# A change to a kernel

A Trainium2 kernel in raw Bass. Each change is traced through the code before it is run; then its result is given, and at the end why.

## The inputs

The reference program's inputs, by name, type and shape:

~~~text
r_item_his: int32 [512, 256]
r_seq_lens: int32 [512]
L0_rec_embedding: float32 [125000, 64]
L0_rec_gate_kernel: float32 [192, 256]
L0_rec_gate_bias: float32 [256]
L0_rec_cand_kernel: float32 [192, 128]
L0_rec_cand_bias: float32 [128]
~~~

## The kernel

This version passes the check below.

~~~python
import concourse.bass as bass
from concourse import mybir
from contextlib import ExitStack
F32 = mybir.dt.float32
F32R = mybir.dt.float32r
BF16 = mybir.dt.bfloat16
I32 = mybir.dt.int32
ALU = mybir.AluOpType
ACT = mybir.ActivationFunctionType
AX = mybir.AxisListType
P = 128
LANES = 2
HALF_STEPS = 2
QUAD_STEPS = 2 * HALF_STEPS
COLS = HALF_STEPS * LANES * P
HOLD = 2.0 ** 100
def gru_kernel(nc, item_his, seq_lens, embedding, gate_kernel, gate_bias, cand_kernel, cand_bias, out):
    B, T = item_his.shape
    N_ITEMS, D = embedding.shape
    H = cand_bias.shape[0]
    GROUPS = B // P
    assert GROUPS == 4 and H == P and 2 * D == P
    STEPS = 2 * T + 2 * QUAD_STEPS
    MASK_BLOCKS = -(-STEPS // P)
    REC = T + 2
    MAX_QUADS = 2 * T // QUAD_STEPS
    sorted_dram = nc.dram_tensor("sorted_dram", [B, REC], I32, kind="Internal").ap()
    ended_dram = nc.dram_tensor("ended_dram", [MASK_BLOCKS * P, LANES * P], BF16, kind="Internal").ap()
    ctx = ExitStack()
    with ctx:
        def sb(name, shape, dt):
            return ctx.enter_context(nc.sbuf_tensor(name, shape, dt))
        def pb(name):
            return ctx.enter_context(nc.psum_tensor(name, [P, COLS], F32))
        def sem(name):
            return ctx.enter_context(nc.semaphore(name))
        len_row_i = sb("len_row_i", [P, B], I32)
        key_row = sb("key_row", [P, B], F32)
        number_row = sb("number_row", [P, B], F32)
        records = sb("records", [P, GROUPS, REC], I32)
        wrap = sb("wrap", [P, GROUPS, T], F32)
        number_col = sb("number_col", [P, GROUPS], F32)
        key_col = sb("key_col", [P, GROUPS], F32)
        above = sb("above", [P, B], F32)
        rank_f = sb("rank_f", [P, GROUPS], F32)
        rank_i = sb("rank_i", [P, GROUPS], I32)
        ranked = sb("ranked", [P, GROUPS, REC], I32)
        items = sb("items", [P, STEPS, LANES], I32)
        len_f = sb("len_f", [P, GROUPS], F32)
        diag = sb("diag", [P, GROUPS, P], F32)
        ones = sb("ones", [P, P], F32)
        ident = sb("ident", [P, P], F32)
        longest = sb("longest", [P, GROUPS], F32)
        quads_i = sb("quads_i", [P, GROUPS], I32)
        quads_s = sb("quads_s", [P, GROUPS], I32)
        quads_f = sb("quads_f", [P, GROUPS], F32)
        lane_quads = sb("lane_quads", [P, LANES], F32)
        counts = sb("counts", [P, 4], I32)
        turn_f = sb("turn_f", [P, LANES], F32)
        first_len = sb("first_len", [P, LANES, P], F32)
        second_end = sb("second_end", [P, LANES, P], F32)
        turn_row = sb("turn_row", [P, LANES, P], F32)
        step_col = sb("step_col", [P, MASK_BLOCKS], F32)
        in_first = sb("in_first", [P, LANES, P], F32)
        in_second = sb("in_second", [P, LANES, P], F32)
        past_turn = sb("past_turn", [P, LANES, P], F32)
        ended = sb("ended", [P, MASK_BLOCKS, LANES * P], BF16)
        w_x = sb("w_x", [P, 3 * H], F32)
        w_x_hi = sb("w_x_hi", [P, 3 * H], F32R)
        w_x_lo = sb("w_x_lo", [P, 3 * H], F32R)
        w_h = sb("w_h", [P, 3 * H], F32)
        bias_row = sb("bias_row", [1, 3 * H], F32)
        bias_rest = sb("bias_rest", [1, 2, 3 * H], F32)
        bias_part = sb("bias_part", [1, 4, 3 * H], BF16)
        bias_w = sb("bias_w", [4, 3 * H], BF16)
        item_now = [sb(f"item_now{j}", [P, 4], I32) for j in range(2)]
        x_raw = [sb(f"x_raw{j}", [P, 4, D], F32) for j in range(2)]
        x_split = [sb(f"x_split{j}", [P, 4, 2, D], F32) for j in range(2)]
        x_parts = [sb(f"x_parts{j}", [P, COLS], F32R) for j in range(2)]
        aux = [sb(f"aux{j}", [4, COLS], BF16) for j in range(2)]
        h = [sb(f"h{l}", [P, P], F32) for l in range(LANES)]
        r_gate = [sb(f"r_gate{l}", [P, P], F32) for l in range(LANES)]
        u_gate = [sb(f"u_gate{l}", [P, P], F32) for l in range(LANES)]
        rh = [sb(f"rh{l}", [P, P], F32) for l in range(LANES)]
        fresh = [sb(f"fresh{l}", [P, P], F32) for l in range(LANES)]
        kept = [sb(f"kept{l}", [P, P], F32) for l in range(LANES)]
        cand = [sb(f"cand{l}", [P, P], F32) for l in range(LANES)]
        first_final = [sb(f"first_final{l}", [P, P], F32) for l in range(LANES)]
        final_rows = sb("final_rows", [P, GROUPS, H], F32)
        RC = [[pb(f"RC{l}{j}") for j in range(2)] for l in range(LANES)]
        U = [pb(f"U{l}") for l in range(LANES)]
        xT = [pb(f"xT{j}") for j in range(2)]
        s_in_len = sem("in_len")
        s_in_his = sem("in_his")
        s_in_w = sem("in_w")
        s_in_bias = sem("in_bias")
        s_bias_rows = sem("bias_rows")
        s_const = sem("const")
        s_pool = sem("pool_chain")
        s_dve = sem("dve_chain")
        s_weights = sem("weights_ready")
        s_rank = sem("rank_ready")
        s_scattered = sem("scattered")
        s_ranked = sem("ranked_landed")
        s_diag = sem("diag_ready")
        s_lens = sem("lens_spread")
        s_counts = sem("counts_ready")
        s_items = sem("items_ready")
        s_ended = sem("ended_ready")
        s_ended_out = sem("ended_stored")
        s_aux = sem("aux_ready")
        s_item_now = sem("item_now_ready")
        s_item_seen = sem("item_now_seen")
        s_x = [sem(f"x_landed{j}") for j in range(2)]
        s_end = [sem(f"ended_landed{j}") for j in range(2)]
        s_xT = sem("xT_ready")
        s_hi = sem("hi_ready")
        s_lo = sem("lo_ready")
        s_parts = sem("x_parts_ready")
        s_xu = sem("x_update_done")
        s_h = [sem(f"h_ready{l}") for l in range(LANES)]
        s_rpre = [sem(f"r_pre{l}") for l in range(LANES)]
        s_upre = [sem(f"u_pre{l}") for l in range(LANES)]
        s_cpre = [sem(f"c_pre{l}") for l in range(LANES)]
        s_r = [sem(f"r_gate{l}") for l in range(LANES)]
        s_u = [sem(f"u_gate{l}") for l in range(LANES)]
        s_c = [sem(f"c_ready{l}") for l in range(LANES)]
        s_rh = [sem(f"rh_ready{l}") for l in range(LANES)]
        s_blend = [sem(f"blend_ready{l}") for l in range(LANES)]
        s_final = sem("final_transposed")
        s_rows = sem("final_rows_ready")
        s_out = sem("out_stored")
        s_loads_over = sem("loads_over")
        block = ctx.enter_context(nc.Block())
        def pair(lane):
            return slice(lane * HALF_STEPS * P, (lane + 1) * HALF_STEPS * P)
        def r_col(step):
            return slice(step * P, (step + 1) * P)
        def c_col(step):
            return r_col(HALF_STEPS + step)
        def quads(eng):
            eng.wait_ge(s_counts, 1)
            return eng.value_load(counts[0:1, 2:3], min_val=1, max_val=MAX_QUADS)
        @block.sync
        def _(sp):
            lens_1 = seq_lens.rearrange("(o b) -> o b", o=1)
            sp.dma_start(len_row_i[:, :], lens_1.to_broadcast([P, B])).then_inc(s_in_len, 16)
            sp.dma_start(records[:, :, T], seq_lens.rearrange("(p g) -> p g", g=GROUPS),
                         allow_slow_non_contiguous=True).then_inc(s_in_len, 16)
            sp.dma_start(records[:, :, 0:T], item_his.rearrange("(p g) t -> p g t", g=GROUPS)).then_inc(s_in_his, 16)
            for half in range(2):
                rows = slice(half * D, half * D + D)
                sp.dma_start(w_x[rows, 0:2 * H], gate_kernel[0:D, :]).then_inc(s_in_w, 16)
                sp.dma_start(w_x[rows, 2 * H:3 * H], cand_kernel[0:D, :]).then_inc(s_in_w, 16)
            sp.dma_start(w_h[:, 0:2 * H], gate_kernel[D:D + H, :]).then_inc(s_in_w, 16)
            sp.dma_start(w_h[:, 2 * H:3 * H], cand_kernel[D:D + H, :]).then_inc(s_in_w, 16)
            sp.dma_start(bias_row[:, 0:2 * H], gate_bias.rearrange("(o b) -> o b", o=1)).then_inc(s_in_bias, 16)
            sp.dma_start(bias_row[:, 2 * H:3 * H], cand_bias.rearrange("(o b) -> o b", o=1)).then_inc(s_in_bias, 16)
            sp.wait_ge(s_weights, 2)
            for row in range(4):
                sp.dma_start(bias_w[row:row + 1, :], bias_part[0:1, row, :]).then_inc(s_bias_rows, 16)
            sp.wait_ge(s_scattered, 16 * GROUPS)
            sp.dma_start(ranked[:, :, :], sorted_dram.rearrange("(g p) c -> p g c", p=P)).then_inc(s_ranked, 16)
            for blk in range(MASK_BLOCKS):
                sp.wait_ge(s_ended, blk + 1)
                sp.dma_start(ended_dram[blk * P:(blk + 1) * P, :], ended[:, blk, :]).then_inc(s_ended_out, 16)
            sp.wait_ge(s_ended_out, 16 * MASK_BLOCKS)
            n = quads(sp)
            def load_ended(j, first_step):
                for l in range(LANES):
                    rows = ended_dram[bass.ds(first_step, HALF_STEPS), l * P:(l + 1) * P]
                    sp.dma_start(aux[j][3:4, pair(l)].rearrange("o (s b) -> o s b", b=P),
                                 rows.unsqueeze(0)).then_inc(s_end[j], 16)
            sp.wait_ge(s_aux, 1)
            load_ended(0, 0)
            load_ended(1, HALF_STEPS)
            with sp.Fori(0, n) as q:
                for j in range(2):
                    sp.wait_ge(s_xu, 2 * q + j + 1)
                    load_ended(j, q * QUAD_STEPS + QUAD_STEPS + j * HALF_STEPS)
            sp.wait_ge(s_end[0], 32 * n + 32)
            sp.wait_ge(s_end[1], 32 * n + 32)
            sp.sem_inc(s_loads_over, 1)
        @block.gpsimd
        def _(pool):
            nc.gpsimd.iota(number_row[:, :], pattern=[[1, B]], base=0, channel_multiplier=0,
                           allow_small_or_imprecise_dtypes=True).then_inc(s_const, 1)
            nc.gpsimd.iota(number_col[:, :], pattern=[[1, GROUPS]], base=0, channel_multiplier=GROUPS,
                           allow_small_or_imprecise_dtypes=True).then_inc(s_const, 1)
            nc.gpsimd.iota(records[:, :, T + 1], pattern=[[1, GROUPS]], base=0,
                           channel_multiplier=GROUPS).then_inc(s_const, 1)
            nc.gpsimd.memset(ident[:, :], 0.0).then_inc(s_pool, 1)
            pool.wait_ge(s_pool, 1)
            nc.gpsimd.affine_select(out=ident[:, :], in_=ident[:, :], compare_op=ALU.not_equal, fill=1.0,
                                    base=0, pattern=[[-1, P]], channel_multiplier=1).then_inc(s_const, 1)
            nc.gpsimd.memset(ones[:, :], 1.0).then_inc(s_const, 1)
            nc.gpsimd.iota(step_col[:, :], pattern=[[P, MASK_BLOCKS]], base=0, channel_multiplier=1,
                           allow_small_or_imprecise_dtypes=True).then_inc(s_const, 1)
            for j in range(2):
                last = nc.gpsimd.memset(aux[j][:, :], 1.0)
            last.then_inc(s_aux, 1)
            pool.wait_ge(s_rank, 1)
            for g in range(GROUPS):
                pool.indirect_dma_start(sorted_dram[:, :], bass.IndirectOffsetOnAxis(rank_i[:, g:g + 1], 0),
                                        records[:, g, :], None).then_inc(s_scattered, 16)
            pool.wait_ge(s_items, 1)
            n = quads(pool)
            def gather(j, k, first_step):
                now = nc.gpsimd.tensor_copy(item_now[j][:, :].rearrange("p (l s) -> p s l", l=LANES),
                                            items[:, bass.ds(first_step, HALF_STEPS), :])
                now.then_inc(s_item_now, 1)
                pool.wait_ge(s_item_now, k + 1)
                pool.sem_inc(s_item_seen, 1)
                for c in range(4):
                    pool.indirect_dma_start(x_raw[j][:, c, :], None, embedding[:, :],
                                            bass.IndirectOffsetOnAxis(item_now[j][:, c:c + 1], 0)).then_inc(s_x[j], 16)
            gather(0, 0, 0)
            gather(1, 1, HALF_STEPS)
            pool.wait_ge(s_lo, 1)
            gather(0, 2, 2 * HALF_STEPS)
            with pool.Fori(0, n) as q:
                for j in range(2):
                    pool.wait_ge(s_lo, 2 * q + j + 2)
                    gather(1 - j, 2 * q + j + 3, q * QUAD_STEPS + (j + 3) * HALF_STEPS)
            for g in range(GROUPS):
                pool.wait_ge(s_rows, g + 1)
                pool.indirect_dma_start(out[:, :], bass.IndirectOffsetOnAxis(ranked[:, g, T + 1:T + 2], 0),
                                        final_rows[:, g, :], None).then_inc(s_out, 16)
            pool.wait_ge(s_out, 16 * GROUPS)
        @block.tensor
        def _(pe):
            pe.wait_ge(s_diag, GROUPS)
            for g in range(GROUPS):
                last = nc.tensor.matmul(xT[1][:, g * P:(g + 1) * P], ones[:, :], diag[:, g, :], start=True, stop=True)
            last.then_inc(s_lens, 1)
            pe.wait_ge(s_bias_rows, 64)
            pe.wait_ge(s_weights, 1)
            n = quads(pe)
            def transposes(j, k):
                pe.wait_ge(s_lo, k + 1)
                for c in range(4):
                    rows = x_split[j][:, c, :, :].rearrange("b t d -> b (t d)")
                    last = nc.tensor.transpose(xT[j][:, c * P:(c + 1) * P], rows, ident[:, :])
                last.then_inc(s_xT, 1)
            def x_side(out_cols, gate, lane, j, start):
                w = slice(gate * H, (gate + 1) * H)
                nc.tensor.matmul(out_cols, w_x_hi[:, w], x_parts[j][:, pair(lane)], start=start, stop=False,
                                 skip_group_check=True)
                nc.tensor.matmul(out_cols, w_x_lo[:, w], x_parts[j][:, pair(lane)], start=False, stop=False,
                                 skip_group_check=True)
                return nc.tensor.matmul(out_cols, bias_w[:, w], aux[j][:, pair(lane)], start=False, stop=False,
                                        skip_group_check=True)
            def x_reset(j, lane):
                return x_side(RC[lane][j][:, 0:HALF_STEPS * P], 0, lane, j, True)
            def x_candidate(j, lane):
                return x_side(RC[lane][j][:, HALF_STEPS * P:], 2, lane, j, False)
            def x_update(j, lane):
                return x_side(U[lane][:, 0:HALF_STEPS * P], 1, lane, j, True)
            def x_wait(j, k, ended_landed):
                pe.wait_ge(s_parts, k + 1)
                pe.wait_ge(s_end[j], ended_landed)
            def recur(out_cols, gate, operand):
                w = slice(gate * H, (gate + 1) * H)
                return nc.tensor.matmul(out_cols, w_h[:, w], operand, start=False, stop=True, skip_group_check=True)
            def reset(j, step, lane, s):
                pe.wait_ge(s_h[lane], s + 1)
                recur(RC[lane][j][:, r_col(step)], 0, h[lane][:, :]).then_inc(s_rpre[lane], 1)
            def update(step, lane):
                recur(U[lane][:, r_col(step)], 1, h[lane][:, :]).then_inc(s_upre[lane], 1)
            def candidate(j, step, lane, s):
                pe.wait_ge(s_rh[lane], s + 1)
                recur(RC[lane][j][:, c_col(step)], 2, rh[lane][:, :]).then_inc(s_cpre[lane], 1)
            transposes(0, 0)
            transposes(1, 1)
            x_wait(0, 0, 32)
            for l in range(LANES):
                x_reset(0, l)
                x_candidate(0, l)
            with pe.Fori(0, n) as q:
                for j in range(2):
                    i = 1 - j
                    k = 2 * q + j
                    s = q * QUAD_STEPS + j * HALF_STEPS
                    reset(j, 0, 0, s)
                    reset(j, 0, 1, s)
                    x_update(j, 0)
                    update(0, 0)
                    x_update(j, 1).then_inc(s_xu, 1)
                    update(0, 1)
                    candidate(j, 0, 0, s)
                    candidate(j, 0, 1, s)
                    transposes(j, k + 2)
                    x_wait(i, k + 1, (q + j + 1) * 32)
                    x_reset(i, 0)
                    reset(j, 1, 0, s + 1)
                    reset(j, 1, 1, s + 1)
                    update(1, 0)
                    update(1, 1)
                    x_candidate(i, 0)
                    candidate(j, 1, 0, s + 1)
                    candidate(j, 1, 1, s + 1)
                    x_reset(i, 1)
                    x_candidate(i, 1)
            for l in range(LANES):
                pe.wait_ge(s_h[l], n * QUAD_STEPS + 1)
            for g, state in enumerate((first_final[0], first_final[1], h[1], h[0])):
                nc.tensor.transpose(xT[1][:, g * P:(g + 1) * P], state[:, :], ident[:, :]).then_inc(s_final, 1)
        @block.scalar
        def _(act):
            def high_part(j, k, landed, transposed):
                act.wait_ge(s_x[j], landed)
                act.wait_ge(s_xT, transposed)
                nc.scalar.copy(x_split[j][:, :, 0, :].bitcast(F32R), x_raw[j][:, :, :]).then_inc(s_hi, 1)
            def reset(j, step, lane, s):
                act.wait_ge(s_rpre[lane], s + 1)
                nc.scalar.activation(r_gate[lane][:, :], RC[lane][j][:, r_col(step)], ACT.Sigmoid).then_inc(s_r[lane], 1)
            def update(step, lane, s):
                act.wait_ge(s_upre[lane], s + 1)
                nc.scalar.activation(u_gate[lane][:, :], U[lane][:, r_col(step)], ACT.Sigmoid).then_inc(s_u[lane], 1)
            def candidate(j, step, lane, s):
                act.wait_ge(s_cpre[lane], s + 1)
                nc.scalar.activation(cand[lane][:, :], RC[lane][j][:, c_col(step)], ACT.Tanh).then_inc(s_c[lane], 1)
            n = quads(act)
            high_part(0, 0, 64, 0)
            high_part(1, 1, 64, 0)
            high_part(0, 2, 128, 1)
            with act.Fori(0, n) as q:
                for j in range(2):
                    s = q * QUAD_STEPS + j * HALF_STEPS
                    for step in range(HALF_STEPS):
                        reset(j, step, 0, s + step)
                        reset(j, step, 1, s + step)
                        update(step, 0, s + step)
                        update(step, 1, s + step)
                        if step == 0:
                            high_part(1 - j, 2 * q + j + 3, (q + j + 2) * 64, 2 * q + j + 2)
                        candidate(j, step, 0, s + step)
                        candidate(j, step, 1, s + step)
        @block.vector
        def _(dve):
            chain = [0]
            def link(ins):
                chain[0] += 1
                ins.then_inc(s_dve, 1)
                dve.wait_ge(s_dve, chain[0])
            dve.wait_ge(s_in_len, 32)
            dve.wait_ge(s_const, 3)
            top = float(T)
            for g_len, g_num, key in ((len_row_i[:, :], number_row[:, :], key_row[:, :]),
                                      (records[:, :, T], number_col[:, :], key_col[:, :])):
                link(nc.vector.tensor_scalar(key, g_len, top, 0.0, ALU.min, ALU.max))
                if g_len.shape[1] == GROUPS:
                    link(nc.vector.tensor_copy(records[:, :, T], key))
                link(nc.vector.scalar_tensor_tensor(key, key, float(B), g_num, ALU.mult, ALU.subtract))
            for g in range(GROUPS):
                link(nc.vector.tensor_scalar(above[:, :], key_row[:, :], key_col[:, g:g + 1], None, ALU.is_gt,
                                             ALU.add, accum_out=rank_f[:, g:g + 1]))
            link(nc.vector.tensor_copy(rank_i[:, :], rank_f[:, :]))
            dve.wait_ge(s_in_his, 16)
            his = records[:, :, 0:T]
            link(nc.vector.tensor_scalar(wrap[:, :, :], his, 0.0, float(N_ITEMS), ALU.is_lt, ALU.mult))
            link(nc.vector.tensor_tensor(wrap[:, :, :], wrap[:, :, :], his, ALU.add))
            link(nc.vector.tensor_scalar(his, wrap[:, :, :], 0.0, float(N_ITEMS - 1), ALU.max, ALU.min))
            nc.vector.memset(items[:, :, :].rearrange("p s l -> p (s l)"), 0).then_inc(s_rank, 1)
            dve.wait_ge(s_rank, 1)
            dve.wait_ge(s_in_w, 96)
            link(nc.vector.tensor_copy(w_x_hi[:, :], w_x[:, :]))
            nc.vector.tensor_tensor(w_x_lo[:, :], w_x[:, :], w_x_hi[:, :].bitcast(F32),
                                    ALU.subtract).then_inc(s_weights, 1)
            dve.wait_ge(s_in_bias, 32)
            link(nc.vector.memset(bias_part[0:1, 3, :], 0.0))
            link(nc.vector.memset(bias_part[0:1, 3, H:2 * H], HOLD))
            link(nc.vector.tensor_copy(bias_part[0:1, 0, :], bias_row[:, :]))
            link(nc.vector.tensor_tensor(bias_rest[:, 0, :], bias_row[:, :], bias_part[0:1, 0, :], ALU.subtract))
            link(nc.vector.tensor_copy(bias_part[0:1, 1, :], bias_rest[:, 0, :]))
            link(nc.vector.tensor_tensor(bias_rest[:, 1, :], bias_rest[:, 0, :], bias_part[0:1, 1, :], ALU.subtract))
            nc.vector.tensor_copy(bias_part[0:1, 2, :], bias_rest[:, 1, :]).then_inc(s_weights, 1)
            dve.wait_ge(s_ranked, 16)
            dve.wait_ge(s_const, 6)
            link(nc.vector.tensor_copy(len_f[:, :], ranked[:, :, T]))
            for g in range(GROUPS):
                nc.vector.tensor_scalar(diag[:, g, :], ident[:, :], len_f[:, g:g + 1], None,
                                        ALU.mult).then_inc(s_diag, 1)
            dve.wait_ge(s_lens, 1)
            lens = xT[1][:, :].rearrange("p (g b) -> p g b", g=GROUPS)
            link(nc.vector.reduce_max(longest[:, :], lens, AX.X))
            link(nc.vector.tensor_scalar(quads_i[:, :], longest[:, :], float(QUAD_STEPS - 1), None, ALU.add))
            link(nc.vector.tensor_scalar(quads_s[:, :], quads_i[:, :], QUAD_STEPS.bit_length() - 1, None,
                                         ALU.logical_shift_right))
            link(nc.vector.tensor_scalar(quads_f[:, :], quads_s[:, :], 1.0, None, ALU.max))
            for l in range(LANES):
                link(nc.vector.tensor_tensor(lane_quads[:, l:l + 1], quads_f[:, l:l + 1],
                                             quads_f[:, GROUPS - 1 - l:GROUPS - l], ALU.add))
            link(nc.vector.tensor_copy(counts[:, 0:2], quads_f[:, 0:2]))
            nc.vector.tensor_tensor(counts[:, 2:3], lane_quads[:, 0:1], lane_quads[:, 1:2], ALU.max).then_inc(s_counts, 1)
            dve.wait_ge(s_counts, 1)
            n_first = [dve.value_load(counts[0:1, l:l + 1], min_val=1, max_val=T // QUAD_STEPS) for l in range(LANES)]
            n = quads(dve)
            for l in range(LANES):
                link(nc.vector.tensor_copy(items[:, 0:T, l], ranked[:, l, 0:T]))
                last = nc.vector.tensor_copy(items[:, bass.ds(n_first[l] * QUAD_STEPS, T), l], ranked[:, GROUPS - 1 - l, 0:T])
                link(last)
            link(nc.vector.tensor_scalar(turn_f[:, :], quads_f[:, 0:LANES], float(QUAD_STEPS), None, ALU.mult))
            nc.vector.memset(h[0][:, :], 0.0).then_inc(s_items, 1)
            for l in range(LANES):
                link(nc.vector.tensor_copy(first_len[:, l, :], lens[:, l, :]))
                link(nc.vector.tensor_scalar(turn_row[:, l, :], ones[:, :], turn_f[:, l:l + 1], None, ALU.mult))
                link(nc.vector.tensor_tensor(second_end[:, l, :], lens[:, GROUPS - 1 - l, :], turn_row[:, l, :], ALU.add))
            for blk in range(MASK_BLOCKS):
                now = step_col[:, blk:blk + 1]
                link(nc.vector.tensor_scalar(in_first[:, :, :], first_len[:, :, :], now, None, ALU.is_gt))
                link(nc.vector.tensor_scalar(in_second[:, :, :], second_end[:, :, :], now, None, ALU.is_gt))
                link(nc.vector.tensor_scalar(past_turn[:, :, :], turn_row[:, :, :], now, None, ALU.is_le))
                link(nc.vector.tensor_tensor(in_second[:, :, :], in_second[:, :, :], past_turn[:, :, :], ALU.mult))
                link(nc.vector.tensor_tensor(in_first[:, :, :], in_first[:, :, :], in_second[:, :, :], ALU.add))
                nc.vector.tensor_scalar(ended[:, blk, :].rearrange("p (l b) -> p l b", l=LANES), in_first[:, :, :],
                                        0.5, None, ALU.is_lt).then_inc(s_ended, 1)
                dve.wait_ge(s_ended, blk + 1)
            dve.wait_ge(s_items, 1)
            nc.vector.memset(h[1][:, :], 0.0).then_inc(s_h[1], 1)
            dve.sem_inc(s_h[0], 1)
            def low_part(j, k):
                dve.wait_ge(s_hi, k + 1)
                nc.vector.tensor_tensor(x_split[j][:, :, 1, :], x_raw[j][:, :, :], x_split[j][:, :, 0, :],
                                        ALU.subtract).then_inc(s_lo, 1)
            def operand(j, k):
                dve.wait_ge(s_xT, k + 1)
                nc.vector.tensor_copy(x_parts[j][:, :], xT[j][:, :]).then_inc(s_parts, 1)
            def reset(lane, s):
                dve.wait_ge(s_r[lane], s + 1)
                nc.vector.tensor_tensor(rh[lane][:, :], r_gate[lane][:, :], h[lane][:, :],
                                        ALU.mult).then_inc(s_rh[lane], 1)
            def keep(lane, s):
                dve.wait_ge(s_u[lane], s + 1)
                nc.vector.tensor_tensor(kept[lane][:, :], u_gate[lane][:, :], h[lane][:, :],
                                        ALU.mult).then_inc(s_blend[lane], 1)
            def blend(lane, s):
                dve.wait_ge(s_c[lane], s + 1)
                nc.vector.scalar_tensor_tensor(fresh[lane][:, :], u_gate[lane][:, :], 1.0, cand[lane][:, :],
                                               ALU.subtract, ALU.mult).then_inc(s_blend[lane], 1)
                dve.wait_ge(s_blend[lane], 2 * s + 2)
            def new_state(to, lane):
                return nc.vector.tensor_tensor(to[:, :], kept[lane][:, :], fresh[lane][:, :], ALU.subtract)
            low_part(0, 0)
            low_part(1, 1)
            low_part(0, 2)
            operand(0, 0)
            operand(1, 1)
            with dve.Fori(0, n) as q:
                for j in range(2):
                    s = q * QUAD_STEPS + j * HALF_STEPS
                    for step in range(HALF_STEPS):
                        reset(0, s + step)
                        reset(1, s + step)
                        keep(0, s + step)
                        keep(1, s + step)
                        if step == 0:
                            low_part(1 - j, 2 * q + j + 3)
                        else:
                            operand(j, 2 * q + j + 2)
                        for lane in range(LANES):
                            blend(lane, s + step)
                            if j == 1 and step == HALF_STEPS - 1:
                                with dve.If(q == n_first[lane] - 1):
                                    new_state(first_final[lane], lane)
                                    nc.vector.memset(h[lane][:, :], 0.0).then_inc(s_h[lane], 1)
                                with dve.Else():
                                    new_state(h[lane], lane).then_inc(s_h[lane], 1)
                            else:
                                new_state(h[lane], lane).then_inc(s_h[lane], 1)
            dve.wait_ge(s_final, GROUPS)
            for g in range(GROUPS):
                nc.vector.tensor_copy(final_rows[:, g, :], xT[1][:, g * P:(g + 1) * P]).then_inc(s_rows, 1)
_INS = ["r_item_his", "r_seq_lens", "L0_rec_embedding", "L0_rec_gate_kernel", "L0_rec_gate_bias",
        "L0_rec_cand_kernel", "L0_rec_cand_bias"]
def kernel(**inputs):
    import numpy as _np
    import concourse.bacc as _bacc
    from concourse import mybir as _mybir
    from concourse.bass_utils import run_bass_kernel_spmd as _run
    nc = _bacc.Bacc("TRN2", target_bir_lowering=False, num_devices=1)
    arrays, args = {}, []
    for name in _INS:
        a = _np.ascontiguousarray(inputs[name])
        arrays[f"in_{name}_dram"] = a
        args.append(nc.dram_tensor(f"in_{name}_dram", a.shape, _mybir.dt.from_np(a.dtype), kind="ExternalInput").ap())
    shape = (inputs["r_item_his"].shape[0], inputs["L0_rec_cand_bias"].shape[0])
    args.append(nc.dram_tensor("out_0_dram", shape, _mybir.dt.float32, kind="ExternalOutput").ap())
    gru_kernel(nc, *args)
    r = _run(nc, [arrays], core_ids=[0])
    return r.results[0]["out_0_dram"]
~~~

## The check

Each version is built for the chip and then run in the instruction-level simulator with its race detector on. The run must end, and the outputs must be finite and agree with the reference within bounds. A version can fail by a data race, a semaphore race, a deadlock, NaN or inf, wrong values, a read of memory that it has not written, or a refusal by the build. The simulator fills memory that was never written with NaN and refuses most reads of bytes that still belong to an earlier tile.

## Change 1, to the kernel above

~~~diff
--- before.py
+++ after.py
@@ -129,6 +129,7 @@
         s_blend = [sem(f"blend_ready{l}") for l in range(LANES)]
         s_final = sem("final_transposed")
         s_rows = sem("final_rows_ready")
+        s_act = sem("act_table")
         s_out = sem("out_stored")
         s_loads_over = sem("loads_over")
         block = ctx.enter_context(nc.Block())
@@ -257,7 +258,7 @@
             def x_update(j, lane):
                 return x_side(U[lane][:, 0:HALF_STEPS * P], 1, lane, j, True)
             def x_wait(j, k, ended_landed):
-                pe.wait_ge(s_parts, k + 1)
+                pe.wait_ge(s_parts, LANES * k + LANES)
                 pe.wait_ge(s_end[j], ended_landed)
             def recur(out_cols, gate, operand):
                 w = slice(gate * H, (gate + 1) * H)
@@ -282,25 +283,25 @@
                     k = 2 * q + j
                     s = q * QUAD_STEPS + j * HALF_STEPS
                     reset(j, 0, 0, s)
-                    reset(j, 0, 1, s)
                     x_update(j, 0)
                     update(0, 0)
+                    transposes(j, k + 2)
+                    candidate(j, 0, 0, s)
+                    reset(j, 0, 1, s)
                     x_update(j, 1).then_inc(s_xu, 1)
                     update(0, 1)
-                    candidate(j, 0, 0, s)
-                    candidate(j, 0, 1, s)
-                    transposes(j, k + 2)
                     x_wait(i, k + 1, (q + j + 1) * 32)
                     x_reset(i, 0)
+                    candidate(j, 0, 1, s)
                     reset(j, 1, 0, s + 1)
+                    update(1, 0)
+                    x_candidate(i, 0)
+                    x_reset(i, 1)
+                    candidate(j, 1, 0, s + 1)
                     reset(j, 1, 1, s + 1)
-                    update(1, 0)
                     update(1, 1)
-                    x_candidate(i, 0)
-                    candidate(j, 1, 0, s + 1)
+                    x_candidate(i, 1)
                     candidate(j, 1, 1, s + 1)
-                    x_reset(i, 1)
-                    x_candidate(i, 1)
             for l in range(LANES):
                 pe.wait_ge(s_h[l], n * QUAD_STEPS + 1)
             for g, state in enumerate((first_final[0], first_final[1], h[1], h[0])):
@@ -311,6 +312,9 @@
                 act.wait_ge(s_x[j], landed)
                 act.wait_ge(s_xT, transposed)
                 nc.scalar.copy(x_split[j][:, :, 0, :].bitcast(F32R), x_raw[j][:, :, :]).then_inc(s_hi, 1)
+            def operand(j, lane, k):
+                act.wait_ge(s_xT, k + 1)
+                nc.scalar.copy(x_parts[j][:, pair(lane)], xT[j][:, pair(lane)]).then_inc(s_parts, 1)
             def reset(j, step, lane, s):
                 act.wait_ge(s_rpre[lane], s + 1)
                 nc.scalar.activation(r_gate[lane][:, :], RC[lane][j][:, r_col(step)], ACT.Sigmoid).then_inc(s_r[lane], 1)
@@ -320,22 +324,27 @@
             def candidate(j, step, lane, s):
                 act.wait_ge(s_cpre[lane], s + 1)
                 nc.scalar.activation(cand[lane][:, :], RC[lane][j][:, c_col(step)], ACT.Tanh).then_inc(s_c[lane], 1)
+            act.wait_ge(s_const, 5)
+            nc.scalar.activation(r_gate[0][:, 0:1], ones[:, 0:1], ACT.Sigmoid).then_inc(s_act, 1)
             n = quads(act)
             high_part(0, 0, 64, 0)
             high_part(1, 1, 64, 0)
             high_part(0, 2, 128, 1)
+            for k in range(2):
+                for lane in range(LANES):
+                    operand(k, lane, k)
             with act.Fori(0, n) as q:
                 for j in range(2):
                     s = q * QUAD_STEPS + j * HALF_STEPS
                     for step in range(HALF_STEPS):
-                        reset(j, step, 0, s + step)
-                        reset(j, step, 1, s + step)
-                        update(step, 0, s + step)
-                        update(step, 1, s + step)
-                        if step == 0:
-                            high_part(1 - j, 2 * q + j + 3, (q + j + 2) * 64, 2 * q + j + 2)
-                        candidate(j, step, 0, s + step)
-                        candidate(j, step, 1, s + step)
+                        for lane in range(LANES):
+                            reset(j, step, lane, s + step)
+                            update(step, lane, s + step)
+                            if step == 0 and lane == 0:
+                                high_part(1 - j, 2 * q + j + 3, (q + j + 2) * 64, 2 * q + j + 2)
+                            candidate(j, step, lane, s + step)
+                            if step == 1:
+                                operand(j, lane, 2 * q + j + 2)
         @block.vector
         def _(dve):
             chain = [0]
@@ -423,9 +432,6 @@
                 dve.wait_ge(s_hi, k + 1)
                 nc.vector.tensor_tensor(x_split[j][:, :, 1, :], x_raw[j][:, :, :], x_split[j][:, :, 0, :],
                                         ALU.subtract).then_inc(s_lo, 1)
-            def operand(j, k):
-                dve.wait_ge(s_xT, k + 1)
-                nc.vector.tensor_copy(x_parts[j][:, :], xT[j][:, :]).then_inc(s_parts, 1)
             def reset(lane, s):
                 dve.wait_ge(s_r[lane], s + 1)
                 nc.vector.tensor_tensor(rh[lane][:, :], r_gate[lane][:, :], h[lane][:, :],
@@ -444,21 +450,15 @@
             low_part(0, 0)
             low_part(1, 1)
             low_part(0, 2)
-            operand(0, 0)
-            operand(1, 1)
             with dve.Fori(0, n) as q:
                 for j in range(2):
                     s = q * QUAD_STEPS + j * HALF_STEPS
                     for step in range(HALF_STEPS):
-                        reset(0, s + step)
-                        reset(1, s + step)
-                        keep(0, s + step)
-                        keep(1, s + step)
-                        if step == 0:
-                            low_part(1 - j, 2 * q + j + 3)
-                        else:
-                            operand(j, 2 * q + j + 2)
                         for lane in range(LANES):
+                            reset(lane, s + step)
+                            keep(lane, s + step)
+                            if step == 0 and lane == 1:
+                                low_part(1 - j, 2 * q + j + 3)
                             blend(lane, s + step)
                             if j == 1 and step == HALF_STEPS - 1:
                                 with dve.If(q == n_first[lane] - 1):
~~~

### Trace

1. The hunks, in order.
- Adds semaphore `s_act`.
- PE `x_wait`: the `s_parts` target goes from `k + 1` to `LANES * k + LANES`.
- PE loop: reordered lane by lane; `transposes(j, k + 2)` moves up; `x_reset(i, 1)` and `x_candidate(i, 1)` move earlier. Banks `RC`, `U`, `xT`.
- ACT gains `operand(j, lane, k)`: copies half of PSUM `xT[j]` into `x_parts[j]` (F32R) and increments `s_parts`.
- ACT gains a warm-up Sigmoid from `ones[:, 0:1]` into `r_gate[0][:, 0:1]` after `s_const >= 5`, four prologue `operand` calls, and a lane-major loop.
- DVE loses `operand` with its `s_xT` wait; the loop becomes lane-major, and `low_part` runs at step 0, lane 1.

2. Warm-up read of `ones`. The increments of `s_const` on Pool are: number_row (1), number_col (2), records (3), affine_select (4), `memset(ones)` (5), step_col (6). All come from one engine. The Trainium skill, "GPSIMD Engine Reference", states per-core program order and completion once all eight cores are done. Each core therefore finishes `ones` before step_col, and five completions include the memset. `ones` is written first.

3. Warm-up write of `r_gate[0][:, 0:1]`. Nobody waits on `s_act`. The next writer is ACT's own `reset(0, 0, 0, 0)`, which covers the whole tile. Between them stand the `s_counts` wait with its `value_load`, three `high_part` copies and four `operand` copies. Is the overwrite ordered? No wait names the warm-up. The reset does wait on `s_rpre[0] >= 1`. That needs PE past `x_wait(0, 0, 32)`, which needs `s_parts >= 2`, the completion of later ACT instructions. ACT's queue is strict FIFO, so the warm-up precedes those copies. DVE reads `r_gate[0]` only after `s_r[0]`. This holds by the chain through `s_parts`.

4. Operand legality. ScalarE reads PSUM and writes SBUF; an F32R output from `nc.scalar.copy` already appears in `high_part`. `pair(lane)` spans 256 columns, the same columns that `x_side` reads.

5. `s_parts` counts. The prologue gives 4: k=0 at 2, k=1 at 4. Half k adds two, for block k+2. `x_wait(i, k + 1, …)` needs 2k+4: k=0 needs 4 (prologue), k=1 needs 6 (both lanes of half 0), and the last half k=2n−1 needs 4n+2 out of a final 4n+4. One engine increments it, so each target is unambiguous.

6. Progress. PE's prologue needs `s_lo` 1 and 2. ACT's `high_part(0, 2, 128, 1)` needs `s_xT >= 1` and gather 2 (`s_lo >= 1`). All are met. Half k=0:
- PE `transposes(0, 2)` needs `s_lo >= 3`, from the DVE prologue.
- ACT `high_part(1, 3, 128, 2)` needs gather 3 (`s_lo >= 2`) and `s_xT >= 2`. Met.
- DVE `low_part(1, 3)` needs `s_hi >= 4`, given at lane 0.
Half k=1: `transposes(1, 3)` needs `s_lo >= 4`, given in half 0. `high_part` k+3 waits `s_xT >= k+2`, from the previous half. Its gather waits `s_lo >= k+2`. The lane chain reset, sigmoid, `rh`, candidate, tanh, blend has the same order on PE, ACT and DVE. ACT `operand(j, lane, k+2)` waits `s_xT >= k+3`, issued early in half k. No cycle forms.

7. Can `transposes(j, k + 2)` overwrite `xT[j]` while ACT still copies block k out? For k≥1, PE passed `x_wait(·, k, …)` in half k−1, `s_parts >= 2k+2`, which covers both lane copies. For k=0 the prologue `x_wait(0, 0, 32)` covers them. For the prologue `transposes(1, 1)` over `lens`: `s_lo >= 2` follows the DVE reads of `lens`, which are linked.

8. Can `operand(j, lane, k+2)` overwrite `x_parts[j]` while PE reads it? The last readers are `x_update(j, 0)` and `x_update(j, 1)` in half k. The lane 0 copy follows ACT `candidate(j, 1, 0)`, which waits `s_cpre[0] >= s+2`; that matmul comes after both. The Trainium skill, "PSUM — Partial Sum Buffer", states that matmuls start and complete in program order. Closed by that wait.

9. Banks `RC[lane][i]`. `x_reset(i, 0)` follows `reset(j, 0, 0, s)`, whose `s_h[0] >= s+1` implies the tanh of step s−1 finished. `x_reset(i, 1)` follows `reset(j, 0, 1, s)` likewise. `x_candidate(i, l)` still follows `x_reset(i, l)`, so its bits are clear and it overwrites. In bank `RC[l][j]`, PE `candidate` waits `s_rh`, after the sigmoid read; the next `reset` waits `s_h`, after the tanh.

10. Banks `U`. `x_update(j, 1)` now sits after `reset(j, 0, 1, s)`, so `s_h[1] >= s+1` covers ACT's last read. `update(1, 0)` follows `reset(j, 1, 0, s + 1)` and `update(1, 1)` follows `reset(j, 1, 1, s + 1)`. Each is covered through `keep`. DVE's write of `h[lane]` follows `s_c`, after PE's `update` matmul read it. `aux[j]` reloads still wait `s_xu`, on the last reader.

11. `x_split` and `x_raw`. `high_part(1-j, k+3)` waits `s_xT >= k+2`, the transposes of block k+1 from that buffer. `low_part` waits `s_hi`, which follows that. Gathers wait `s_lo`. Unchanged in substance.

12. The tail. In the last half, j=1, k=2n−1. ACT ends with `candidate(1, 1, 0)`, `operand(1, 0, 2n+1)`, lane 1 reset and update, `candidate(1, 1, 1)`, then `operand(1, 1, 2n+1)`, which reads `xT[1][:, 256:512]`. PE then waits only `s_h[l] >= n * QUAD_STEPS + 1` and transposes into `xT[1]`. Before the change the last copy was on DVE ahead of `new_state`, so `s_h` covered it. Does it still? The lane 0 copy precedes the lane 1 tanh, so `s_h[1]` covers it. The lane 1 copy is issued after the tanh that increments `s_c[1]`. DVE's `blend` and `new_state` raise `s_h[1]` with no dependence on it. Its increment takes `s_parts` to 4n+4, while PE's highest wait is 4n+2 (step 5). The final transposes g=2 and g=3 write columns 256:512, the bytes ACT reads, and g=0 and g=1 write the same bank. DVE's `final_rows` copies read that bank too. Nothing orders the ACT read against them. The same PSUM page states that two engines on one bank and quadrant collide.

13. Weighing. The loop makes progress and its counts agree, so the run should reach the tail. There the last `operand(1, 1, 2n+1)` read of `xT[1]` is unordered against PE's final transposes, for every n and on every schedule. The copied data is never used, so values need not be wrong, but the race detector should flag it. The warm-up overwrite of step 3 is a weaker candidate in the same class. The forecast is a data race on PSUM `xT[1]`.

Verdict before the run: it fails with a data race (chance of passing: 8 in 100).

### Result

The version failed with a data race.

~~~text
PsumBankConflict: PSUM bank conflict (core 0): PE WRITE(xT1) and the earlier Activation READ(xT1) both use PSUM bank 7, partitions 0-31, and nothing orders them: the earlier instruction is Activation instruction #2408 and engine PE is only synchronized with Activation instructions through #2407.
Prior Instruction I-621 : ACT TensorCopy wait:S[xT_ready]>=R[Activation_tmp_610] out=[dt.float32r@x_parts1_set+256:[[512, 128], [1, 256]]] in=[dt.float32@xT1_set+256:[[512, 128], [1, 256]]]  update:S[x_parts_ready]++1
Current Instruction I-494 :  PE Matmult wait:S[h_ready1]>=R[PE_tmp_490] out=[dt.float32@xT1_set:[[512, 128], [1, 128]]] in=[dt.float32@ident_set:[[128, 128], [1, 128]], dt.float32@first_final0_set:[[128, 128], [1, 128]]] start_tensor_calc=True stop_tensor_calc=True is_transpose=True tile_size=(128, 128) tile_position=(0, 0)  update:S[final_transposed]++1
~~~

## Trying a fix

Step 12 found it: Activation #2408, I-621, is its lane 1 copy (x_parts1 and xT1, both +256). PE's wait on `h_ready1` reaches only #2407, and I-494, transpose g=0, writes xT1 from column 0 in the same bank 7. PE must wait for that copy's `s_parts` increment.

~~~diff
--- before.py
+++ after.py
@@ -305,4 +305,5 @@
             for l in range(LANES):
                 pe.wait_ge(s_h[l], n * QUAD_STEPS + 1)
+            pe.wait_ge(s_parts, 2 * LANES * n + 2 * LANES)
             for g, state in enumerate((first_final[0], first_final[1], h[1], h[0])):
                 nc.tensor.transpose(xT[1][:, g * P:(g + 1) * P], state[:, :], ident[:, :]).then_inc(s_final, 1)
~~~

Four prologue copies and four per turn of the loop make 4n+4, exactly the new target, so the wait holds until the last ACT copy has finished and every final transpose follows it. That copy needs only `s_xT >= 2n + 2`, already given in the last half, so no deadlock arises. A count off by one would hang. The warm-up write or a later fault could still show, but the run had already reached the tail. Chance of passing: 92 in 100.

The patched version passed the check.

The run confirms that the patch cures the fault; it was not run on a chip. It keeps the whole change and gives up only the overlap of the last copy with the final transposes. "A count off by one would hang" is true of 4n+5; 4n+3 would leave the race. Putting `operand(j, lane, 2 * q + j + 2)` before ScalarE's `candidate` should also bring the copy under `s_h`, not run.

## Why change 1 failed

The Trainium skill, "PSUM — Partial Sum Buffer", states that two engines on one bank and quadrant collide even at disjoint columns. Before the change the copy ran on VectorE, ahead of the `new_state` that increments `s_h`, so PE's last waits covered it. A chip would be harmed whenever the two overlap (not run): that page reports a `PSUM_COLLISION` error with status 1004, although the copied block is never used.

The trace in hindsight. Step 12 decided it, together with the counts of step 5. Its "g=0 and g=1 write the same bank" already named the reported kind of pair. The second candidate of step 13, the warm-up write of `r_gate[0][:, 0:1]`, stands unchanged in the patched version, which passed; step 3 had found its order through `s_parts`. The VectorE `final_rows` reads of step 12 are ordered by the repair through `s_final`.

To carry over. When a PSUM evacuation moves to another engine, list the waits that covered it only through the old engine's queue order, and check the code after the loop. Compare the final count of the copy's semaphore with the highest wait before the next engine touches any column of that bank in the same quadrant. If that wait falls short, look for another chain that orders the copy, as `s_h` did before the change.
